# A change to a kernel

A Trainium2 kernel in Tile for eight cores. Each change is traced through the code before it is run; then its result is given, and at the end why.

## The reference

~~~python
import numpy as np
import jax
import jax.numpy as jnp
def _softmax(x, axis=-1):
    return jax.nn.softmax(x, axis=axis)
def _gelu(x):
    return jax.nn.gelu(x, approximate=True)
def _silu(x):
    return jax.nn.silu(x)
def _sigmoid(x):
    return jax.nn.sigmoid(x)
def _layernorm(x, axis=-1, eps=1e-5):
    m = jnp.mean(x, axis=axis, keepdims=True)
    v = jnp.var(x, axis=axis, keepdims=True)
    return (x - m) / jnp.sqrt(v + eps)
def _scatter_add(tgt, idx, src, axis=0):
    return tgt.at[idx].add(src)
def _segment_sum(src, seg, n):
    return jax.ops.segment_sum(src, seg, n)
kernel_name = 'mk_adj_preln_d2_adj_512_3db684'
def setup_float32(seed: int = 0):
    np.random.seed(seed)
    _w = jnp.asarray
    def _rec_inputs():
        import jax
        import jax.numpy as jnp
        _gk = jax.random.key(0)
        x = -0.0005207 + 1.001 * jax.random.normal(jax.random.fold_in(_gk, 1), (4096, 512), jnp.float32)
        _w = (1.0 + jnp.arange(4096, dtype=jnp.float32)) ** -0.5
        _w = _w / _w.mean()
        _pij = jnp.clip(0.00195312 * _w[:, None] * _w[None, :], 0.0, 1.0)
        _a = jax.random.uniform(jax.random.fold_in(_gk, 2), (4096, 4096)) < _pij
        _a = jnp.logical_or(_a, jnp.eye(4096, dtype=bool))
        _af = _a.astype(jnp.float32)
        adj = _af
        return x, adj
    x, adj = _rec_inputs()
    def _L0_gnn_setup():
        import jax, jax.numpy as jnp
        import numpy as np
        N = 4096
        IN = 512
        H = 8
        D = 64
        EDGE_PROB = 0.01
        key = jax.random.key(0)
        kx, ka, kw, ko, kd = jax.random.split(key, 5)
        x = jax.random.normal(kx, (N, IN), dtype=jnp.float32)
        adj = (jax.random.uniform(ka, (N, N)) < EDGE_PROB).astype(jnp.float32)
        adj = jnp.maximum(adj, jnp.eye(N, dtype=jnp.float32))
        W = jax.random.normal(kw, (H, IN, D), dtype=jnp.float32) * (1.0 / np.sqrt(IN))
        a_origin = jax.random.normal(ko, (H, D), dtype=jnp.float32) * 0.1
        a_dst = jax.random.normal(kd, (H, D), dtype=jnp.float32) * 0.1
        return {'x': x, 'adj': adj, 'W': W, 'a_origin': a_origin, 'a_dst': a_dst}
    _L0_gnn_all = _L0_gnn_setup()
    _L0_gnn_in = {k: v for k, v in _L0_gnn_all.items() if k in ('W', 'a_origin', 'a_dst', )}
    del _L0_gnn_all
    def _L1_gnn_setup():
        import jax, jax.numpy as jnp
        import numpy as np
        N = 4096
        INPUT_DIM = 512
        KEY_DIM = 64
        OUT_DIM = 512
        N_HEADS = 8
        def _xavier_normal(key, shape, gain):
            fan_in, fan_out = (shape[-2], shape[-1])
            std = gain * (2.0 / (fan_in + fan_out)) ** 0.5
            return jax.random.normal(key, shape, dtype=jnp.float32) * std
        key = jax.random.key(0)
        kx, ka, kk, kq, kv, ko = jax.random.split(key, 6)
        gain = 2.0 ** 0.5
        node_matrix = jax.random.normal(kx, (N, INPUT_DIM), dtype=jnp.float32)
        adjacency_matrix = jax.random.randint(ka, (N, N), 0, 2).astype(jnp.float32)
        Wks = _xavier_normal(kk, (N_HEADS, INPUT_DIM, KEY_DIM), gain)
        Wqs = _xavier_normal(kq, (N_HEADS, INPUT_DIM, KEY_DIM), gain)
        Wvs = _xavier_normal(kv, (N_HEADS, INPUT_DIM, KEY_DIM), gain)
        Wo = _xavier_normal(ko, (N_HEADS, KEY_DIM, OUT_DIM), gain)
        return {'node_matrix': node_matrix, 'adjacency_matrix': adjacency_matrix, 'Wks': Wks, 'Wqs': Wqs, 'Wvs': Wvs, 'Wo': Wo}
    _L1_gnn_all = _L1_gnn_setup()
    _L1_gnn_in = {k: v for k, v in _L1_gnn_all.items() if k in ('Wks', 'Wqs', 'Wvs', 'Wo', )}
    del _L1_gnn_all
    return {
        "x": x,
        "adj": adj,
        "L0_gnn_W": _L0_gnn_in["W"],
        "L0_gnn_a_origin": _L0_gnn_in["a_origin"],
        "L0_gnn_a_dst": _L0_gnn_in["a_dst"],
        "L1_gnn_Wks": _L1_gnn_in["Wks"],
        "L1_gnn_Wqs": _L1_gnn_in["Wqs"],
        "L1_gnn_Wvs": _L1_gnn_in["Wvs"],
        "L1_gnn_Wo": _L1_gnn_in["Wo"],
    }
def reference_float32(x, adj, L0_gnn_W, L0_gnn_a_origin, L0_gnn_a_dst, L1_gnn_Wks, L1_gnn_Wqs, L1_gnn_Wvs, L1_gnn_Wo):
    import jax
    import jax.numpy as jnp
    def _L0_gnn_ref(x, adj, W, a_origin, a_dst):
        import jax, jax.numpy as jnp
        import numpy as np
        N = 4096
        IN = 512
        H = 8
        D = 64
        EDGE_PROB = 0.01
        mx = jnp.einsum('nf,hfd->hnd', x, W)
        s_i = jnp.einsum('hnd,hd->hn', mx, a_origin)
        t_j = jnp.einsum('hnd,hd->hn', mx, a_dst)
        logits = s_i[:, :, None] + t_j[:, None, :]
        neg_inf = jnp.finfo(logits.dtype).min
        masked = jnp.where(adj[None] > 0, logits, neg_inf)
        attn = jax.nn.softmax(masked, axis=-1)
        out_h = jnp.einsum('hij,hjd->hid', attn, mx)
        return jnp.transpose(out_h, (1, 0, 2)).reshape(N, H * D)
    def _L1_gnn_ref(node_matrix, adjacency_matrix, Wks, Wqs, Wvs, Wo):
        import jax, jax.numpy as jnp
        import numpy as np
        N = 4096
        INPUT_DIM = 512
        KEY_DIM = 64
        OUT_DIM = 512
        N_HEADS = 8
        def _xavier_normal(key, shape, gain):
            fan_in, fan_out = (shape[-2], shape[-1])
            std = gain * (2.0 / (fan_in + fan_out)) ** 0.5
            return jax.random.normal(key, shape, dtype=jnp.float32) * std
        n = adjacency_matrix.shape[0]
        adj = jnp.maximum(adjacency_matrix, jnp.eye(n, dtype=adjacency_matrix.dtype))
        keys = jnp.einsum('nj,hjk->hnk', node_matrix, Wks)
        queries = jnp.einsum('nj,hjk->hnk', node_matrix, Wqs)
        values = jnp.einsum('nj,hjk->hnk', node_matrix, Wvs)
        key_dim = Wks.shape[-1]
        atts = jnp.einsum('hqk,hmk->hqm', queries, keys) / key_dim ** 0.5
        atts = atts - 1e+16 * (1.0 - adj)[None, :, :]
        atts = jax.nn.softmax(atts, axis=-1)
        return jnp.einsum('hqm,hmk,hko->qo', atts, values, Wo)
    h = jnp.maximum(_layernorm(x, axis=-1), 0.0)
    x = x + _L0_gnn_ref(h, adj, L0_gnn_W, L0_gnn_a_origin, L0_gnn_a_dst)
    h = jnp.maximum(_layernorm(x, axis=-1), 0.0)
    x = x + _L1_gnn_ref(h, adj, L1_gnn_Wks, L1_gnn_Wqs, L1_gnn_Wvs, L1_gnn_Wo)
    return x
_drawn_inputs = setup_float32
def setup_float32(seed=0):
    import zlib
    import numpy as np
    out = dict(_drawn_inputs(seed))
    spreads = {}
    factors = {}
    for name, (base, spread) in spreads.items():
        noise = np.random.default_rng([zlib.crc32(name.encode()), seed]).standard_normal(out[name].shape)
        drawn = base * np.exp(spread * noise) if base else spread * noise
        out[name] = jnp.asarray(drawn.astype(out[name].dtype))
    for name, factor in factors.items():
        out[name] = (out[name] * factor).astype(out[name].dtype)
    return out
def setup_inputs():
    return {k: jnp.asarray(v).astype(jnp.bfloat16) for k, v in setup_float32(0).items()}
def reference(**inputs):
    out = reference_float32(**{k: v.astype(jnp.float32) for k, v in inputs.items()})
    return jax.tree.map(lambda v: v.astype(jnp.bfloat16), out)
~~~

## The kernel

This version passes the check below.

~~~python
from contextlib import ExitStack
import concourse.bass as bass
from concourse import mybir
from concourse.masks import make_identity
from concourse.replica_groups import CoreAddress, get_dma_mask_from_physical, logical_to_physical_core_id
BF = mybir.dt.bfloat16
F32 = mybir.dt.float32
U32 = mybir.dt.uint32
I32 = mybir.dt.int32
ALU = mybir.AluOpType
ACT = mybir.ActivationFunctionType
AX = mybir.AxisListType
ENG = mybir.EngineType
GROUPS = [list(range(8))]
ROUND = 12582912.0
NT = 4
START = ((0, 4, 6), (0, 0, 6), (0, 0, 6), (0, 0, 5))
NS = (9, 9, 8, 8)
OFF = (0, NS[0], NS[0] + NS[1], NS[0] + NS[1] + NS[2])
NSUM = sum(NS)
PARTS = ((0, 16), (16, 24), (24, 32))
AW = 130
KVW = 512 + 8 * 65
def input_shard_spec():
    return {}
def kernel(tc, ins, outs):
    nc = tc.nc
    x, adj, out = ins["x"], ins["adj"], outs[0]
    W0, a_dst = ins["L0_gnn_W"], ins["L0_gnn_a_dst"]
    Wk, Wq, Wv, Wo = (ins["L1_gnn_" + n] for n in ("Wks", "Wqs", "Wvs", "Wo"))
    pid = nc.sync.partition_id()
    adjTd = [nc.dram_tensor(f"adjTd{t}", [4097, AW], BF) for t in range(NT)]
    kvd = nc.dram_tensor("kvd", [4097, KVW], BF)
    outd = nc.dram_tensor("outd", [NT, 8, 128, 512], BF)
    nc.scalar.preload_act_table_set("natural_log_exp_and_others")
    with tc.sbuf_pool(name="keep", bufs=1) as kp, tc.sbuf_pool(name="work", bufs=2) as wp, \
            tc.psum_pool(name="ps", bufs=2) as pp, tc.manual_schedule(engines={ENG.SP, ENG.Pool}), ExitStack() as ctx:
        xt = kp.tile([128, NT, 512], BF, name="xt")
        nc.sync.dma_start(out=xt[:], in_=x[:].rearrange("(k t c) f -> c k t f", t=NT, c=8)[bass.ds(pid, 1)])
        ab = kp.tile([128, 8, 64], BF, name="ab")
        nc.scalar.dma_start(out=ab[:], in_=a_dst[:].rearrange('h d -> (h d)').unsqueeze(0).to_broadcast([128, 512]))
        w0 = kp.tile([128, 8, 4, 64], BF, name="w0")
        nc.sync.dma_start(out=w0[:], in_=W0[:].rearrange("h (p k) d -> p h k d", k=4))
        zrow = kp.tile([1, KVW], BF, name="zrow")
        nc.vector.memset(zrow[:], 0.0)
        nc.sync.dma_start(out=kvd[0:1, :], in_=zrow[:])
        for t in range(NT):
            nc.scalar.dma_start(out=adjTd[t][0:1, :], in_=zrow[:, 0:AW])
        ident = kp.tile([128, AW], BF, name="ident")
        nc.vector.memset(ident[:, 128:AW], 1.0)
        make_identity(nc, ident[:, 0:128])
        idn = ident[:, 0:128]
        eps = kp.tile([128, 1], F32, name="eps")
        nc.vector.memset(eps[:], 1e-5)
        early = tc.sbuf_pool(name="early", bufs=1)
        ep = early.__enter__()
        adjn = ep.tile([128, NT, 4096], BF, name="adjn")
        av = adj[:].rearrange("(k t c) j -> c k t j", t=NT, c=8)
        for t in range(NT):
            nc.sync.dma_start(out=adjn[:, t, :], in_=av[bass.ds(pid, 1), :, t, :])
        G = kp.tile([128, NT, 520], BF, name="G")
        Gall = [kp.tile([128, 8, 520], BF, name=f"Gall{t}") for t in range(NT)]
        KV = kp.tile([128, NT, KVW], BF, name="KV")
        adjT = kp.tile([128, NT, 32, AW], BF, name="adjT")
        x1 = kp.tile([128, NT, 512], F32, name="x1")
        QT = kp.tile([128, 4, 512], BF, name="QT")
        masks = kp.tile([128, NSUM, AW], BF, name="masks")
        idx_m = kp.tile([128, NSUM], I32, name="idx_m")
        idx_kv = kp.tile([128, NSUM], I32, name="idx_kv")
        tri = ep.tile([128, 128], BF, name="tri")
        nc.gpsimd.memset(tri[:], 1.0)
        nc.gpsimd.affine_select(out=tri[:], in_=tri[:], pattern=[[1, 128]], compare_op=ALU.is_gt, fill=0.0, base=0, channel_multiplier=-1)
        slots = ep.tile([128, max(NS)], BF, name="slots")
        nc.gpsimd.iota(slots[:], pattern=[[1, max(NS)]], base=0, channel_multiplier=0, allow_small_or_imprecise_dtypes=True)
        iok = ep.tile([128, 1], F32, name="iok")
        nc.gpsimd.iota(iok[:], pattern=[[0, 1]], base=0, channel_multiplier=1, allow_small_or_imprecise_dtypes=True)
        ikt = ep.tile([128, 32], BF, name="ikt")
        nc.gpsimd.iota(ikt[:], pattern=[[1, 32]], base=1, channel_multiplier=0, allow_small_or_imprecise_dtypes=True)
        onesm = ep.tile([128, 128], BF, name="onesm")
        nc.gpsimd.memset(onesm[:], 1.0)
        ioa = ep.tile([128, 128, 32], BF, name="ioa")
        nc.gpsimd.iota(ioa[:], pattern=[[1, 128], [0, 32]], base=0, channel_multiplier=0, allow_small_or_imprecise_dtypes=True)
        onesf = ep.tile([128, 32], F32, name="onesf")
        nc.gpsimd.memset(onesf[:], 1.0)
        nc.gpsimd.memset(KV[:, :, 512:].rearrange("p t (h e) -> p t h e", e=65)[:, :, :, 64:65], 1.0)
        cc_cm = tc.collective(
            replica_groups=GROUPS,
            shared_outs=[g[:] for g in Gall] + [kvd[:], outd[:]],
            sems=3 * NT,
        )
        cc = cc_cm.__enter__()
        def ln_stats(srcs):
            n = len(srcs)
            mv = wp.tile([128, n, 2], F32, name="mv")
            for i, s in enumerate(srcs):
                st = wp.tile([128, 6], F32, name="st")
                nc.vector.bn_stats(out=st[:], in_=s)
                nc.vector.bn_aggr(out=mv[:, i, :], in_=st[:])
            rs = wp.tile([128, n, 2], F32, name="rs")
            nc.scalar.activation(rs[:, :, 0], mv[:, :, 1], ACT.Ln, bias=eps[:])
            nc.scalar.activation(rs[:, :, 0], rs[:, :, 0], ACT.Exp, scale=-0.5)
            nc.vector.scalar_tensor_tensor(out=rs[:, :, 1], in0=mv[:, :, 0], scalar=-1.0, in1=rs[:, :, 0], op0=ALU.mult, op1=ALU.mult)
            return rs
        def norm_T(src, rs, hT):
            hn = wp.tile([128, 512], BF, name="hn")
            nc.vector.tensor_scalar(out=hn[:], in0=src, scalar1=rs[:, 0:1], scalar2=rs[:, 1:2], op0=ALU.mult, op1=ALU.add)
            pt = pp.tile([128, 4, 128], BF, name="pt", tag="tr")
            hv = hn[:].rearrange("q (i k) -> q k i", k=4)
            for k in range(4):
                nc.tensor.transpose(pt[:, k, :], hv[:, k, :], idn)
            nc.scalar.activation(hT, pt[:], ACT.Relu)
        rs0 = ln_stats([xt[:, t, :] for t in range(NT)])
        wtmp = wp.tile([128, 8, 4, 64], BF, name="wtmp", bufs=1)
        nc.vector.tensor_tensor(out=wtmp[:], in0=w0[:], in1=ab[:].unsqueeze(2).to_broadcast([128, 8, 4, 64]), op=ALU.mult)
        wa = kp.tile([128, 4, 8], BF, name="wa")
        waf = wp.tile([128, 8, 4], F32, name="waf", bufs=1)
        nc.vector.tensor_reduce(out=waf[:], in_=wtmp[:], op=ALU.add, axis=AX.X)
        nc.vector.tensor_copy(wa[:], waf[:].rearrange("p h k -> p k h"))
        for t in range(NT):
            hT0 = wp.tile([128, 4, 128], BF, name="hT0")
            norm_T(xt[:, t, :], rs0[:, t, :], hT0[:])
            pt8 = pp.tile([128, 1, 8], F32, name="pt8", tag="tr")
            for k in range(4):
                nc.tensor.matmul(pt8[:, 0, 0:8], hT0[:, k, :], wa[:, k, :], start=(k == 0), stop=(k == 3))
            pm = pp.tile([128, 8, 64], F32, name="pm", tag="tr")
            for k in range(4):
                nc.tensor.matmul(pm[:], hT0[:, k, :], w0[:, :, k, :], start=(k == 0), stop=(k == 3))
            nc.scalar.activation(G[:, t, 512:520], pt8[:, 0, 0:8], ACT.Exp)
            nc.vector.tensor_tensor(
                out=G[:, t, 0:512].rearrange("p (h d) -> p h d", h=8), in0=pm[:],
                in1=G[:, t, 512:520].unsqueeze(2).to_broadcast([128, 8, 64]), op=ALU.mult)
            n = cc.remote_dma_broadcast_einops(Gall[t][:], G[:, t, :], remote_sem=cc.sems[t], repeat="R p f -> S p R f")
            cc.wait_inc(cc.sems[t], n, acquire=[Gall[t][:]])
        wk = kp.tile([128, 8, 4, 64], BF, name="wk")
        wqp = kp.tile([128, 4, 8, 64], BF, name="wqp")
        wv = kp.tile([128, 8, 4, 64], BF, name="wv")
        wo = kp.tile([128, 4, 512], BF, name="wo")
        weights = (
            (wk, Wk[:].rearrange("h (p k) d -> p h k d", k=4)), (wv, Wv[:].rearrange("h (p k) d -> p h k d", k=4)),
            (wqp, Wq[:].rearrange("h (p k) d -> p k h d", k=4)), (wo, Wo[:].rearrange("(p two) d o -> (two d) p o", two=2)))
        a4 = adjn[:].rearrange("q t (k kt) -> q t kt k", kt=32)
        EVAC = ("sv", "ssv", "sssv", "s")
        lists = [dict() for _ in range(NT)]
        def transpose_adj(t, g0=0, g1=6):
            for g in range(g0, g1):
                k0 = 6 * g
                nk = min(6, 32 - k0)
                spare = t < 2 and g % 3 == 2
                pt = pp.tile([128, 2, 512], F32, name="pta", tag="acc2" if spare else "s", bufs=1 if spare else 2)
                for u in range(nk):
                    nc.tensor.matmul(pt[:, u // 3, (u % 3) * AW:(u % 3 + 1) * AW], a4[:, t, k0 + u, :], ident[:], start=True, stop=True)
                if nk == 6:
                    src = pt[:, :, 0:3 * AW]
                    dst = adjT[:, t, k0:k0 + 6, :].rearrange("p (b u) q -> p b (u q)", b=2)
                else:
                    src = pt[:, 0, 0:nk * AW]
                    dst = adjT[:, t, k0:k0 + nk, :].rearrange("p u q -> p (u q)")
                e = EVAC[t][g % len(EVAC[t])]
                if e == "s":
                    nc.scalar.copy(dst, src)
                else:
                    (nc.vector if e == "v" else nc.gpsimd).tensor_copy(dst, src)
        def store_adj(t):
            nc.sync.dma_start(out=adjTd[t][1:, :].rearrange("(k kt) q -> k kt q", kt=32), in_=adjT[:, t, :, :])
        def load_weight(n):
            nc.sync.dma_start(out=weights[n][0][:], in_=weights[n][1])
        def list_counts(t):
            L = lists[t]
            fl = L["fl"] = ep.tile([128, 32], F32, name="fl", bufs=2)
            nc.vector.tensor_scalar(out=fl[:], in0=adjT[:, t, :, 128], scalar1=1.0, scalar2=None, op0=ALU.min)
            inc = L["inc"] = ep.tile([128, 32], F32, name="inc", bufs=2)
            tot = ep.tile([128, 3], BF, name="tot", bufs=2)
            for u, (a, b) in enumerate(PARTS):
                nc.vector.tensor_tensor_scan(out=inc[:, a:b], data0=onesf[:, a:b], data1=fl[:, a:b], initial=0.0, op0=ALU.mult, op1=ALU.add)
                nc.vector.tensor_copy(tot[:, u:u + 1], inc[:, b - 1:b])
            pb = pp.tile([128, 6], F32, name="pb", tag="tr")
            nc.tensor.matmul(pb[:, 0:3], tri[:], tot[:], start=True, stop=True)
            nc.tensor.matmul(pb[:, 3:6], onesm[:], tot[:], start=True, stop=True)
            base = L["base"] = ep.tile([128, 6], F32, name="base", bufs=2)
            nc.vector.tensor_copy(base[:], pb[:])
            for u in range(2):
                nc.vector.tensor_scalar(out=base[:, 3 + u:4 + u], in0=base[:, 3 + u:4 + u], scalar1=128.0 * START[t][u + 1], scalar2=None, op0=ALU.max)
                nc.vector.tensor_tensor(out=base[:, u + 1:u + 2], in0=base[:, u + 1:u + 2], in1=base[:, 3 + u:4 + u], op=ALU.add)
                nc.vector.tensor_tensor(out=base[:, 4 + u:5 + u], in0=base[:, 4 + u:5 + u], in1=base[:, 3 + u:4 + u], op=ALU.add)
        def list_slots(t):
            L = lists[t]
            fl, inc, base = L["fl"], L["inc"], L["base"]
            pos = ep.tile([128, 32], F32, name="pos", bufs=2)
            for u, (a, b) in enumerate(PARTS):
                nc.vector.scalar_tensor_tensor(out=pos[:, a:b], in0=inc[:, a:b], scalar=base[:, u:u + 1], in1=fl[:, a:b], op0=ALU.add, op1=ALU.mult)
            nc.vector.tensor_scalar(out=pos[:], in0=pos[:], scalar1=-1.0, scalar2=None, op0=ALU.add)
            hi = ep.tile([128, 32], F32, name="hi", bufs=2)
            nc.vector.tensor_scalar(out=hi[:], in0=pos[:], scalar1=-63.75, scalar2=1.0 / 128, op0=ALU.add, op1=ALU.mult)
            nc.vector.tensor_scalar(out=hi[:], in0=hi[:], scalar1=ROUND, scalar2=-ROUND, op0=ALU.add, op1=ALU.add)
            lo = ep.tile([128, 32], BF, name="lo", bufs=2)
            nc.vector.scalar_tensor_tensor(out=lo[:], in0=hi[:], scalar=-128.0, in1=pos[:], op0=ALU.mult, op1=ALU.add)
            hib = ep.tile([128, 32], BF, name="hib", bufs=2)
            nc.vector.tensor_copy(hib[:], hi[:])
            ns = NS[t]
            oneh = ep.tile([128, 32, max(NS)], BF, name="oneh", bufs=2)
            nc.vector.tensor_tensor(out=oneh[:, :, 0:ns], in0=hib[:].unsqueeze(2).to_broadcast([128, 32, ns]),
                                    in1=slots[:, 0:ns].unsqueeze(1).to_broadcast([128, 32, ns]), op=ALU.is_equal)
            rhs = L["rhs"] = ep.tile([128, 32, 2, max(NS)], BF, name="rhs", bufs=2)
            nc.vector.tensor_scalar(out=rhs[:, :, 0, 0:ns], in0=oneh[:, :, 0:ns], scalar1=iok[:], scalar2=None, op0=ALU.mult)
            nc.vector.tensor_tensor(out=rhs[:, :, 1, 0:ns], in0=oneh[:, :, 0:ns], in1=ikt[:].unsqueeze(2).to_broadcast([128, 32, ns]), op=ALU.mult)
            oh = L["oh"] = ep.tile([128, 128, 32], BF, name="oh", bufs=2)
            nc.vector.tensor_tensor(out=oh[:], in0=lo[:].unsqueeze(1).to_broadcast([128, 128, 32]), in1=ioa[:], op=ALU.is_equal)
        def list_keys(t):
            ns, oh, rhs = NS[t], lists[t]["oh"], lists[t]["rhs"]
            pl = pp.tile([128, 2, max(NS)], F32, name="pl", tag="tr")
            for kt in range(32):
                nc.tensor.matmul(pl[:, :, 0:ns], oh[:, :, kt], rhs[:, kt, :, 0:ns], start=(kt == 0), stop=(kt == 31))
            li = ep.tile([128, max(NS)], F32, name="li", bufs=2)
            nc.vector.tensor_copy(li[:, 0:ns], pl[:, 1, 0:ns])
            c = slice(OFF[t], OFF[t] + ns)
            nc.vector.scalar_tensor_tensor(out=idx_m[:, c], in0=pl[:, 0, 0:ns], scalar=32.0, in1=li[:, 0:ns], op0=ALU.mult, op1=ALU.add)
            nc.vector.scalar_tensor_tensor(out=li[:, 0:ns], in0=li[:, 0:ns], scalar=128.0, in1=pl[:, 0, 0:ns], op0=ALU.mult, op1=ALU.add)
            nc.vector.tensor_scalar(out=idx_kv[:, c], in0=li[:, 0:ns], scalar1=-127.0, scalar2=0.0, op0=ALU.add, op1=ALU.max)
        def gather_masks(t):
            for c in range(NS[t]):
                i = OFF[t] + c
                nc.gpsimd.indirect_dma_start(
                    out=masks[:, i, :], out_offset=None, in_=adjTd[t][:],
                    in_offset=bass.IndirectOffsetOnAxis(ap=idx_m[:, i:i + 1].bitcast(U32), axis=0))
        accs, hTs = {}, {}
        def aggregate(t, k0, k1):
            if k0 == 0:
                accs[t] = pp.tile([128, 2, 512], F32, name="acc", tag="s" if t % 2 else "acc2", bufs=2 if t % 2 else 1)
            for kt in range(k0, k1):
                l = adjT[:, t, kt, 0:128]
                g = Gall[kt // 8]
                nc.tensor.matmul(accs[t][:, 0, :], l, g[:, kt % 8, 0:512], start=(kt == 0), stop=(kt == 31))
                nc.tensor.matmul(accs[t][:, 1, 0:8], l, g[:, kt % 8, 512:520], start=(kt == 0), stop=(kt == 31))
        def residual(t):
            acc = accs.pop(t)
            rd = wp.tile([128, 8], F32, name="rd")
            nc.vector.reciprocal(rd[:], acc[:, 1, 0:8])
            x1t = x1[:, t, :]
            nc.vector.tensor_tensor(out=x1t.rearrange("p (h d) -> p h d", h=8), in0=acc[:, 0, :].rearrange("p (h d) -> p h d", h=8),
                                    in1=rd[:].unsqueeze(2).to_broadcast([128, 8, 64]), op=ALU.mult)
            nc.vector.tensor_tensor(out=x1t, in0=x1t, in1=xt[:, t, :], op=ALU.add)
            return ln_stats([x1t])
        def normed(t, rs):
            hTs[t] = wp.tile([128, 4, 128], BF, name="hT")
            norm_T(x1[:, t, :], rs[:, 0, :], hTs[t][:])
        def project_qkv(t):
            hT = hTs.pop(t)
            pkv = pp.tile([128, 2, 512], F32, name="pkv", tag="s")
            for u, w in enumerate((wk, wv)):
                for k in range(4):
                    nc.tensor.matmul(pkv[:, u, :], hT[:, k, :], w[:, :, k, :], start=(k == 0), stop=(k == 3))
            nc.scalar.copy(KV[:, t, 0:512], pkv[:, 0, :])
            nc.vector.tensor_copy(KV[:, t, 512:].rearrange("p (h e) -> p h e", e=65)[:, :, 0:64], pkv[:, 1, :].rearrange("p (h d) -> p h d", h=8))
            dst = kvd[1 + 1024 * t:1025 + 1024 * t, :].rearrange("(R p) f -> R p f", R=8)
            n = cc.remote_dma_broadcast_einops(dst, KV[:, t, :], remote_sem=cc.sems[NT + t], repeat="R p f -> S R p f")
            cc.wait_inc(cc.sems[NT + t], n, acquire=[dst])
            pq = pp.tile([128, 4, 128], F32, name="pq", tag="tr")
            for p in range(4):
                for k in range(4):
                    nc.tensor.matmul(pq[:, p, :], wqp[:, k, 2 * p:2 * p + 2, :].rearrange("p h d -> p (h d)"), hT[:, k, :], start=(k == 0), stop=(k == 3))
            nc.scalar.copy(QT[:, :, t * 128:(t + 1) * 128], pq[:])
        order = tc.manual_schedule(engines={ENG.PE})
        order.__enter__()
        transpose_adj(0)
        transpose_adj(1)
        store_adj(1)
        store_adj(0)
        list_counts(0)
        list_slots(0)
        transpose_adj(2)
        store_adj(2)
        for n in range(4):
            load_weight(n)
        list_counts(1)
        list_slots(1)
        aggregate(0, 0, 8)
        list_keys(0)
        gather_masks(0)
        transpose_adj(3, 0, 3)
        list_counts(2)
        aggregate(0, 8, 12)
        transpose_adj(3, 3, 6)
        store_adj(3)
        aggregate(0, 12, 16)
        list_keys(1)
        gather_masks(1)
        list_slots(2)
        list_counts(3)
        aggregate(0, 16, 32)
        list_slots(3)
        rs = residual(0)
        aggregate(1, 0, 8)
        list_keys(2)
        aggregate(1, 8, 15)
        normed(0, rs)
        aggregate(1, 15, 19)
        project_qkv(0)
        gather_masks(2)
        aggregate(1, 19, 24)
        list_keys(3)
        aggregate(1, 24, 32)
        early.__exit__(None, None, None)
        rs = residual(1)
        aggregate(2, 0, 15)
        normed(1, rs)
        aggregate(2, 15, 19)
        project_qkv(1)
        gather_masks(3)
        aggregate(2, 19, 32)
        def send(cc, t, Y):
            sem = cc.sems[2 * NT + t]
            for arm in tc.SwitchCoreId([ENG.Pool, ENG.SP], n=128):
                lead = arm.logical - arm.logical % 8
                phys = [logical_to_physical_core_id(lead + r, arm.node_id_4) for r in range(8)]
                root = CoreAddress.from_physical(phys[0])
                engines = [get_dma_mask_from_physical(p, phys[0]) for p in phys]
                me = arm.logical % 8
                cc.remote_dma(outd[t, me], Y[:], remote_sem=sem, pid=root.pnc, routing_id=root.rid, dma_engine_mask=engines[me])
                if me == 0:
                    cc.wait_inc(sem, sum(m.bit_count() for m in engines), acquire=[outd[t]])
                    nc.sync.dma_start(out=out[:].rearrange("(k t r) f -> t r k f", t=NT, r=8)[t], in_=outd[t])
        seq = [(t, c) for t, c0, c1 in ((0, 0, 6), (1, 0, 9), (0, 6, 9), (2, 0, 8), (3, 0, 8)) for c in range(c0, c1)]
        N = len(seq)
        AHEAD = 9
        ap_ = ctx.enter_context(tc.sbuf_pool(name="att", bufs=3))
        gp = ctx.enter_context(tc.sbuf_pool(name="gat", bufs=AHEAD + 5))
        ends0 = max(i for i in range(N) if seq[i][0] == 0)
        ends = {max(i for i in range(N) if seq[i][0] == t): t for t in range(NT)}
        kvs, kTs, Pms, avs, os_, Ys, ready = {}, {}, {}, {}, {}, {}, {}
        part = wp.tile([128, 2, 260], F32, name="part", bufs=1)
        def slot(i):
            return OFF[seq[i][0]] + seq[i][1]
        def gather(i):
            kvs[i] = gp.tile([128, KVW], BF, name="kv")
            nc.gpsimd.indirect_dma_start(
                out=kvs[i][:], out_offset=None, in_=kvd[0:1 + 128 * PARTS[max(u for u in range(3) if seq[i][1] >= START[seq[i][0]][u])][1], :],
                in_offset=bass.IndirectOffsetOnAxis(ap=idx_kv[:, slot(i):slot(i) + 1].bitcast(U32), axis=0))
        def keys(i):
            pt = pp.tile([128, 4, 128], BF, name="ptk", tag="tr")
            for p in range(4):
                nc.tensor.transpose(pt[:, p, :], kvs[i][:, p * 128:(p + 1) * 128], idn)
            kTs[i] = ap_.tile([128, 4, 128], BF, name="kT")
            nc.vector.tensor_copy(kTs[i][:], pt[:])
        def scores(i):
            t = seq[i][0]
            kT = kTs.pop(i)
            s = pp.tile([128, 2, 4, 128], F32, name="s", tag="s")
            for p in range(4):
                for u in range(2):
                    nc.tensor.matmul(s[:, u, p, :], kT[64 * u:64 * u + 64, p, :], QT[64 * u:64 * u + 64, p, t * 128:(t + 1) * 128], start=True, stop=True)
            P = ap_.tile([128, 8, 128], BF, name="P")
            nc.scalar.activation(P[:], s[:].rearrange("k u p q -> k (u p) q"), ACT.Exp, scale=0.125)
            Pms[i] = ap_.tile([128, 2, 4, 128], BF, name="Pm", bufs=5)
            nc.vector.tensor_tensor(out=Pms[i][:].rearrange("k u p q -> k (u p) q"), in0=P[:],
                                    in1=masks[:, slot(i), 0:128].unsqueeze(1).to_broadcast([128, 8, 128]), op=ALU.mult)
        def first(i):
            return i == 0 or (seq[i - 1][0] != seq[i][0])
        def last(i):
            return i == N - 1 or (seq[i + 1][0] != seq[i][0])
        def values(i):
            t = seq[i][0]
            if first(i):
                avs[t] = pp.tile([128, 2, 512], F32, name="av", tag="acc2", bufs=1)
            accv = avs[t][:, :, 0:260].rearrange("p b (h e) -> p b h e", e=65)
            Pm, kv = Pms.pop(i), kvs.pop(i)
            for h in range(8):
                nc.tensor.matmul(accv[:, h // 4, h % 4, :], Pm[:, h % 2, h // 2, :], kv[:, 512 + 65 * h:577 + 65 * h],
                                 start=(first(i) and h % 4 == 0), stop=last(i), skip_group_check=True)
            if last(i) and t == 0:
                if i < ends0:
                    nc.vector.tensor_copy(part[:], avs.pop(t)[:, :, 0:260])
        def norm(t):
            acc = avs.pop(t)
            sums = ap_.tile([128, 2, 260], F32, name="sums", bufs=2)
            if t == 0:
                nc.vector.tensor_tensor(out=sums[:], in0=acc[:, :, 0:260], in1=part[:], op=ALU.add)
            else:
                nc.scalar.copy(sums[:, 0, :], acc[:, 0, 0:260])
                nc.vector.tensor_copy(sums[:, 1, :], acc[:, 1, 0:260])
            sv = sums[:].rearrange("p b (h e) -> p (b h) e", e=65)
            rd = wp.tile([128, 8], F32, name="rd1")
            nc.vector.reciprocal(rd[:], sv[:, :, 64])
            os_[t] = ap_.tile([128, 8, 64], BF, name="o", bufs=2)
            nc.vector.tensor_tensor(out=os_[t][:], in0=sv[:, :, 0:64], in1=rd[:].unsqueeze(2).to_broadcast([128, 8, 64]), op=ALU.mult)
        def norm_T1(t):
            pt = pp.tile([128, 4, 128], BF, name="pto", tag="tr")
            of = os_[t][:].rearrange("q h d -> q (h d)")
            for p in range(4):
                nc.tensor.transpose(pt[:, p, :], of[:, p * 128:(p + 1) * 128], idn)
            os_[t] = ap_.tile([128, 4, 128], BF, name="oT", bufs=2)
            nc.scalar.copy(os_[t][:], pt[:])
        def project(t):
            oT = os_.pop(t)
            py = pp.tile([128, 512], F32, name="py", tag="tr")
            for p in range(4):
                nc.tensor.matmul(py[:], oT[:, p, :], wo[:, p, :], start=(p == 0), stop=(p == 3))
            Ys[t] = ap_.tile([128, 512], BF, name="Y", bufs=2)
            nc.vector.tensor_tensor(out=Ys[t][:], in0=py[:], in1=x1[:, t, :], op=ALU.add)
        todo, after, state = [], {}, dict(hold=False, g=0, k=0)
        def gathers(n):
            while state["g"] < min(n, N):
                gather(state["g"])
                state["g"] += 1
        def transposed(n):
            while state["k"] < min(n, N):
                keys(state["k"])
                state["k"] += 1
        def step(i):
            transposed(i + 2)
            if i < N:
                scores(i)
                todo.append(i)
            if state["hold"]:
                state["hold"] = False
            else:
                while len(todo) > 2 or (todo and i >= N):
                    j = todo.pop(0)
                    values(j)
                    if j in ends:
                        norm(ends[j])
                        d = 2 if i < N else 1
                        after[i + d] = (norm_T1, ends[j])
                        after[i + 2 * d] = (project, ends[j])
                    if last(j):
                        state["hold"] = i < N
                        break
            if i in after:
                stage, t = after.pop(i)
                stage(t)
                if stage is project:
                    ready[t] = i
            for t in list(Ys):
                if i >= ready[t] + (2 if i + AHEAD >= N else 2 + AHEAD):
                    send(cc, t, Ys.pop(t))
        rs = residual(2)
        aggregate(3, 0, 15)
        normed(2, rs)
        aggregate(3, 15, 19)
        gathers(START[0][1])
        project_qkv(2)
        aggregate(3, 19, 30)
        transposed(2)
        aggregate(3, 30, 32)
        rs = residual(3)
        gathers(AHEAD)
        for i in range(3):
            step(i)
        normed(3, rs)
        project_qkv(3)
        i = 3
        while i < N or todo or after or Ys:
            gathers(i + AHEAD + 1)
            step(i)
            i += 1
        order.__exit__(None, None, None)
        cc_cm.__exit__(None, None, None)
~~~

## The check

Each version is built for the chip and then run in the instruction-level simulator with its race detector on. The run must end, and the outputs must be finite and agree with the reference within bounds. A version can fail by a data race, a semaphore race, a deadlock, NaN or inf, wrong values, a read of memory that it has not written, or a refusal by the build. The simulator fills memory that was never written with NaN and refuses most reads of bytes that still belong to an earlier tile. Tile gives a tile its slot at its first write; tiles of one tag take their slots in the order in which the code first writes them, while other ready work may be reordered; a deadlock over slots is found when the kernel is built.

## Change 1, to the kernel above

~~~diff
--- before.py
+++ after.py
@@ -14,7 +14,7 @@
 GROUPS = [list(range(8))]
 ROUND = 12582912.0
 NT = 4
-START = ((0, 4, 6), (0, 0, 6), (0, 0, 6), (0, 0, 5))
+START = ((0, 4, 6), (0, 4, 6), (0, 0, 6), (0, 0, 5))
 NS = (9, 9, 8, 8)
 OFF = (0, NS[0], NS[0] + NS[1], NS[0] + NS[1] + NS[2])
 NSUM = sum(NS)
@@ -31,7 +31,8 @@
     pid = nc.sync.partition_id()
     adjTd = [nc.dram_tensor(f"adjTd{t}", [4097, AW], BF) for t in range(NT)]
     kvd = nc.dram_tensor("kvd", [4097, KVW], BF)
-    outd = nc.dram_tensor("outd", [NT, 8, 128, 512], BF)
+    outd = nc.dram_tensor("outd", [NT - 1, 8, 128, 512], BF)
+    outl = nc.dram_tensor("outl", [2, 8, 128, 256], BF)
     nc.scalar.preload_act_table_set("natural_log_exp_and_others")
     with tc.sbuf_pool(name="keep", bufs=1) as kp, tc.sbuf_pool(name="work", bufs=2) as wp, \
             tc.psum_pool(name="ps", bufs=2) as pp, tc.manual_schedule(engines={ENG.SP, ENG.Pool}), ExitStack() as ctx:
@@ -85,8 +86,8 @@
         nc.gpsimd.memset(KV[:, :, 512:].rearrange("p t (h e) -> p t h e", e=65)[:, :, :, 64:65], 1.0)
         cc_cm = tc.collective(
             replica_groups=GROUPS,
-            shared_outs=[g[:] for g in Gall] + [kvd[:], outd[:]],
-            sems=3 * NT,
+            shared_outs=[g[:] for g in Gall] + [kvd[:], outd[:], outl[:]],
+            sems=3 * NT + 1,
         )
         cc = cc_cm.__enter__()
         def ln_stats(srcs):
@@ -139,7 +140,7 @@
             (wk, Wk[:].rearrange("h (p k) d -> p h k d", k=4)), (wv, Wv[:].rearrange("h (p k) d -> p h k d", k=4)),
             (wqp, Wq[:].rearrange("h (p k) d -> p k h d", k=4)), (wo, Wo[:].rearrange("(p two) d o -> (two d) p o", two=2)))
         a4 = adjn[:].rearrange("q t (k kt) -> q t kt k", kt=32)
-        EVAC = ("sv", "ssv", "sssv", "s")
+        EVAC = ("sv", "sv", "ssv", "s")
         lists = [dict() for _ in range(NT)]
         def transpose_adj(t, g0=0, g1=6):
             for g in range(g0, g1):
@@ -272,26 +273,26 @@
         for n in range(4):
             load_weight(n)
         list_counts(1)
+        transpose_adj(3, 0, 2)
         list_slots(1)
-        aggregate(0, 0, 8)
+        for g in range(2, 6):
+            aggregate(0, 2 * g - 4, 2 * g - 2)
+            transpose_adj(3, g, g + 1)
+        store_adj(3)
         list_keys(0)
         gather_masks(0)
-        transpose_adj(3, 0, 3)
         list_counts(2)
-        aggregate(0, 8, 12)
-        transpose_adj(3, 3, 6)
-        store_adj(3)
-        aggregate(0, 12, 16)
+        aggregate(0, 8, 20)
+        list_slots(2)
         list_keys(1)
         gather_masks(1)
-        list_slots(2)
         list_counts(3)
-        aggregate(0, 16, 32)
+        aggregate(0, 20, 32)
+        rs = residual(0)
         list_slots(3)
-        rs = residual(0)
-        aggregate(1, 0, 8)
+        aggregate(1, 0, 6)
         list_keys(2)
-        aggregate(1, 8, 15)
+        aggregate(1, 6, 15)
         normed(0, rs)
         aggregate(1, 15, 19)
         project_qkv(0)
@@ -307,21 +308,23 @@
         project_qkv(1)
         gather_masks(3)
         aggregate(2, 19, 32)
-        def send(cc, t, Y):
-            sem = cc.sems[2 * NT + t]
+        outv = out[:].rearrange("(k t r) f -> t r k f", t=NT, r=8)
+        def send(cc, t, pieces):
             for arm in tc.SwitchCoreId([ENG.Pool, ENG.SP], n=128):
                 lead = arm.logical - arm.logical % 8
                 phys = [logical_to_physical_core_id(lead + r, arm.node_id_4) for r in range(8)]
                 root = CoreAddress.from_physical(phys[0])
                 engines = [get_dma_mask_from_physical(p, phys[0]) for p in phys]
                 me = arm.logical % 8
-                cc.remote_dma(outd[t, me], Y[:], remote_sem=sem, pid=root.pnc, routing_id=root.rid, dma_engine_mask=engines[me])
+                for Y, dst, sem, _ in pieces:
+                    cc.remote_dma(dst[me], Y[:], remote_sem=sem, pid=root.pnc, routing_id=root.rid, dma_engine_mask=engines[me])
                 if me == 0:
-                    cc.wait_inc(sem, sum(m.bit_count() for m in engines), acquire=[outd[t]])
-                    nc.sync.dma_start(out=out[:].rearrange("(k t r) f -> t r k f", t=NT, r=8)[t], in_=outd[t])
-        seq = [(t, c) for t, c0, c1 in ((0, 0, 6), (1, 0, 9), (0, 6, 9), (2, 0, 8), (3, 0, 8)) for c in range(c0, c1)]
+                    for _, dst, sem, o in pieces:
+                        cc.wait_inc(sem, sum(m.bit_count() for m in engines), acquire=[dst])
+                        nc.sync.dma_start(out=o, in_=dst)
+        seq = [(t, c) for t, c0, c1 in ((0, 0, 4), (1, 0, 9), (0, 4, 9), (2, 0, 8), (3, 0, 8)) for c in range(c0, c1)]
         N = len(seq)
-        AHEAD = 9
+        AHEAD = 11
         ap_ = ctx.enter_context(tc.sbuf_pool(name="att", bufs=3))
         gp = ctx.enter_context(tc.sbuf_pool(name="gat", bufs=AHEAD + 5))
         ends0 = max(i for i in range(N) if seq[i][0] == 0)
@@ -368,20 +371,40 @@
                                  start=(first(i) and h % 4 == 0), stop=last(i), skip_group_check=True)
             if last(i) and t == 0:
                 if i < ends0:
-                    nc.vector.tensor_copy(part[:], avs.pop(t)[:, :, 0:260])
+                    nc.scalar.copy(part[:], avs.pop(t)[:, :, 0:260])
         def norm(t):
             acc = avs.pop(t)
             sums = ap_.tile([128, 2, 260], F32, name="sums", bufs=2)
             if t == 0:
                 nc.vector.tensor_tensor(out=sums[:], in0=acc[:, :, 0:260], in1=part[:], op=ALU.add)
             else:
-                nc.scalar.copy(sums[:, 0, :], acc[:, 0, 0:260])
-                nc.vector.tensor_copy(sums[:, 1, :], acc[:, 1, 0:260])
+                nc.scalar.copy(sums[:], acc[:, :, 0:260])
             sv = sums[:].rearrange("p b (h e) -> p (b h) e", e=65)
             rd = wp.tile([128, 8], F32, name="rd1")
             nc.vector.reciprocal(rd[:], sv[:, :, 64])
             os_[t] = ap_.tile([128, 8, 64], BF, name="o", bufs=2)
             nc.vector.tensor_tensor(out=os_[t][:], in0=sv[:, :, 0:64], in1=rd[:].unsqueeze(2).to_broadcast([128, 8, 64]), op=ALU.mult)
+        def finish(t):
+            acc = avs.pop(t)
+            py = pp.tile([128, 2, 512], F32, name="pyl", tag="s")
+            oT = ap_.tile([128, 4, 128], BF, name="oT", bufs=2)
+            for u in range(2):
+                sv = acc[:, u, 0:260].rearrange("p (h e) -> p h e", e=65)
+                rd = wp.tile([128, 4], F32, name="rdl")
+                nc.vector.reciprocal(rd[:], sv[:, :, 64])
+                o = ap_.tile([128, 4, 64], BF, name="ol", bufs=2)
+                nc.vector.tensor_tensor(out=o[:], in0=sv[:, :, 0:64], in1=rd[:].unsqueeze(2).to_broadcast([128, 4, 64]), op=ALU.mult)
+                pt = pp.tile([128, 2, 128], BF, name="ptl", tag="tr")
+                of = o[:].rearrange("q h d -> q (h d)")
+                for p in range(2):
+                    nc.tensor.transpose(pt[:, p, :], of[:, p * 128:(p + 1) * 128], idn)
+                nc.scalar.copy(oT[:, 2 * u:2 * u + 2, :], pt[:])
+            for v in range(2):
+                for p in range(4):
+                    nc.tensor.matmul(py[:, v, 0:256], oT[:, p, :], wo[:, p, 256 * v:256 * v + 256], start=(p == 0), stop=(p == 3))
+                Y = ap_.tile([128, 256], BF, name="Yl", bufs=2)
+                nc.vector.tensor_tensor(out=Y[:], in0=py[:, v, 0:256], in1=x1[:, t, 256 * v:256 * v + 256], op=ALU.add)
+                Ys[t, v] = Y
         def norm_T1(t):
             pt = pp.tile([128, 4, 128], BF, name="pto", tag="tr")
             of = os_[t][:].rearrange("q h d -> q (h d)")
@@ -417,10 +440,13 @@
                     j = todo.pop(0)
                     values(j)
                     if j in ends:
+                        if j == N - 1:
+                            finish(ends[j])
+                            send(cc, ends[j], [(Ys.pop((ends[j], v)), outl[v], cc.sems[3 * NT - 1 + v], outv[ends[j]][:, :, 256 * v:256 * v + 256]) for v in range(2)])
+                            break
                         norm(ends[j])
-                        d = 2 if i < N else 1
-                        after[i + d] = (norm_T1, ends[j])
-                        after[i + 2 * d] = (project, ends[j])
+                        after[i + 2] = (norm_T1, ends[j])
+                        after[i + 4] = (project, ends[j])
                     if last(j):
                         state["hold"] = i < N
                         break
@@ -431,20 +457,20 @@
                     ready[t] = i
             for t in list(Ys):
                 if i >= ready[t] + (2 if i + AHEAD >= N else 2 + AHEAD):
-                    send(cc, t, Ys.pop(t))
+                    send(cc, t, [(Ys.pop(t), outd[t], cc.sems[2 * NT + t], outv[t])])
         rs = residual(2)
         aggregate(3, 0, 15)
         normed(2, rs)
         aggregate(3, 15, 19)
-        gathers(START[0][1])
+        gathers(8)
         project_qkv(2)
         aggregate(3, 19, 30)
         transposed(2)
         aggregate(3, 30, 32)
         rs = residual(3)
-        gathers(AHEAD)
         for i in range(3):
             step(i)
+        gathers(13)
         normed(3, rs)
         project_qkv(3)
         i = 3
~~~

### Trace

1. Hunks, in order.
- `START[1]` becomes (0,4,6): slot bases of tile 1 and the row range of its gathers.
- `outd` shrinks to 3 tiles; `outl` [2,8,128,256] is added; semaphores go from 12 to 13; `shared_outs` gains `outl`.
- `EVAC`: which engine evacuates the tile 1 and tile 2 transposes.
- The order of `transpose_adj(3)`, `aggregate(0)`, `list_*` and `residual(0)` changes.
- `send` takes a list of pieces.
- `seq` splits tile 0 as 4+5; `AHEAD` is 11, so the `kv` tag has 16 buffers.
- `part` and `sums` are copied by ScalarE. New `finish` uses tags "s" and "tr", with SBUF tiles `rdl`, `ol`, `oT`, `Yl`.
- `step` handles the last tile itself. `gathers(8)` stands before `project_qkv(2)`; `gathers(13)` stands after three steps and before `project_qkv(3)`.

2. START for tile 1. In `list_counts`, column 3 becomes max(tot0, 512), and column 1 adds that. Column 4 becomes max(tot1 + column 3, 768), and column 2 adds it. So part 1 starts at or above 512 and part 2 at or above 768. Slots 0-3 hold only part 0, slots 4-5 at most parts 0-1, and slots 6-8 may hold part 2. Is 9 × 128 = 1152 enough? The degree law gives roughly 530, 215 and 215 keys, so part 2 ends near 980. The `max` lines close this.

3. Reordered lists. `oh` and `rhs` have two buffers. `list_slots(2)` follows `list_keys(0)`, and `list_slots(3)` follows `list_keys(1)`, so each third tile finds its predecessor already consumed in program order. The new loop runs g=2..5 with `aggregate(0, 0, 2)`, (2,4), (4,6), (6,8); the next call is `aggregate(0, 8, 20)`, then (20,32). kt 0..31 are covered once, with start at 0 and stop at 31. `transpose_adj(3, 0, 2)` plus g=2..5 covers groups 0..5 before `store_adj(3)`. These transposes use tag "s" while `acc` 0 is in "acc2".

4. EVAC. Only "s" and "v" occur, so GpSimd never meets PSUM.

5. send. Does any semaphore serve two streams? Tiles 0..2 use `cc.sems[8..10]`; the last uses `3 * NT - 1 + v` = 11 and 12, and 13 semaphores exist. `outd[t]` is used for t=0..2. `outl[v]` [8,128,256] matches `outv[3][:, :, 256v:256v+256]`, also [8,128,256]. Each semaphore has one waiter with one total, so the piece split is consistent.

6. finish. `pyl` [128,2,512] fp32 is two banks in tag "s"; `ptl` fits tag "tr". PSUM is 2×2 + 1×2 + 2×1 = 8 banks. Each `tensor_tensor` has one PSUM input (`sv` or `py`) and one SBUF input. Both halves of `oT` are written before the v loop reads p=0..3. The two output groups lie in different banks. `j == N - 1` breaks after sending, so the integer loop over `Ys` never sees a tuple key.

7. Space. In bytes per partition: keep about 128,370, work about 12,800, att about 31,810, gat 16 × 2064 = 33,024. The sum is about 206,000 against about 208 KiB, so it fits by about 7,000.

8. Early gathers. The new `seq` has indices 0..3 = (0,0..3), 4..12 = (1,0..8), 13..17 = (0,4..8). `gathers(8)` issues (0,0..3) and (1,0..3). Every c is below 4, so u=0 and the source is `kvd[0:2049]`: zero row plus KV tiles 0 and 1, already acquired by `project_qkv(0)` and `(1)`. That one is sound, and it is why START[1][1] became 4.

9. `gathers(13)`. It issues indices 8..12 = (1,4), (1,5), (1,6), (1,7), (1,8). For c=4 and 5, `max(u ... c >= START[1][u])` gives u=1 and rows 0..3072, KV tiles 0..2; `project_qkv(2)` has run. For c=6, 7, 8 it gives u=2, `PARTS[2][1]` = 32, and the source is `kvd[0:4097]`.

10. Who writes rows 3073..4096 before that read? `dst = kvd[1 + 1024 * t:1025 + 1024 * t, :]` with t=3 covers exactly them, and it is issued only in `project_qkv(3)`, printed two lines after `gathers(13)`. `cc.wait_inc(cc.sems[NT + t], n, acquire=[dst])` for t=3 is there too. No earlier line writes these rows; the zero store touches only `kvd[0:1]`.

11. Do the indices really reach those rows? `idx_kv` is 128·(kt+1) + k − 127 = 1 + 128·kt + k. Part 2 is kt=24..31, giving rows 3073..4096, and it fills tile 1's slots from position 768 on, that is slot 6 and onward, with about 215 keys. Slots 6 and 7 therefore hold real tile 3 rows.

12. Could a dependency pull the gather behind the tile 3 write? Dependencies run from earlier accesses to later ones in the traced order; here the read is earlier, so it can only delay the later local write. Pool and SP are also under `manual_schedule`. In the version before, `gathers(9)` at this place reached only (0,0..5) and (1,0..2), all with u at most 1; u=2 gathers came after `project_qkv(3)`.

13. Consequence. A core's own tile 3 slice cannot have been sent when its gather runs, and `normed(3, rs)` is still to come. The rows are unwritten DRAM, filled with NaN. The `kv` tiles would later carry that into `keys(10)` and `values(10)`. Beside this, another core's broadcast of tile 3 is not ordered with this core's gather, so a race on `kvd` exists as well. A peer running ahead fills only its own slice.

14. Weighing. The read of never-written `kvd` rows happens on any schedule, at the gather itself. The cross-core race on the same rows is second: it shows only when the remote write lands or is compared. NaN in the output is third, a result of the first. The forecast is a failure by an unwritten read, with the race as the main alternative report.

Verdict before the run: it reads memory that it has not written, or goes out of bounds (chance of passing: 4 in 100).

### Result

The version produced NaN or inf.

~~~text
concourse.bass_interp.WorkerFailure: Worker process crashed during simulation: 1 (exit code 1), 2 (exit code 1), 5 (exit code 1), 8 (exit code 1)
Worker 1 raised bass_rust.NonfiniteError: kvd has 132096 nan elements, 100% of the runs that the gather moves
(The other workers' errors are in this exception's `raised`, and on stderr.)
~~~

## Trying a fix

Steps 9 to 13 found it: the message's 132096 elements are 128 rows of `KVW` = 1032, a whole slot of unwritten rows, likely (1,6), index 10. Before `project_qkv(3)` only indices below 10 may be gathered; stopping there keeps (1,4) and (1,5) early.

~~~diff
--- before.py
+++ after.py
@@ -471,5 +471,5 @@
         for i in range(3):
             step(i)
-        gathers(13)
+        gathers(10)
         normed(3, rs)
         project_qkv(3)
~~~

Indices 8 and 9 read at most `kvd[0:3073]`, written and acquired by then. The loop's first `gathers(i + AHEAD + 1)` issues indices 10 to 14 after `project_qkv(3)`, which acquires the last rows; 15 gathers fit the 16 `kv` buffers. The hidden risk is the later code, `finish` and the two-piece `send`, which the stopped run had not reached; its keys, semaphores 11 and 12, banks and buffer counts add up. Chance of passing: 90 in 100.

The patched version passed the check.

The run confirms that the unwritten read is gone and that nothing behind it fails; it was not run on a chip. The patch cures the fault and gives up three early gathers, (1,6) to (1,8). "only indices below 10 may be gathered" is too strict: (0,4) and (0,5), indices 13 and 14, also stop at row 3072, but `gathers` cannot skip to them. Moving `gathers(13)` below `project_qkv(3)` would also serve (not run), giving up (1,4) and (1,5) as well.

## Why change 1 failed

A gather must be written after the `cc.wait_inc` that names its rows in `acquire=`. The call only declares a count; this core's later accesses to those rows wait for it and its earlier ones do not, so nothing holds a gather written above it. Before the change `gathers(AHEAD)` stopped at index 8, (1,2), whose source ends at row 3072.

A chip would be harmed: the gather is ordered ahead of this core's own tile 3 write, so for the rows of that slice at least it would take old DRAM contents into attention (not run).

The trace in hindsight. The forecast was right as to cause: steps 9 to 11 decided it, by finding the u=2 gathers, the later writer and the index arithmetic. Recounted: 1 + 128·24 = 3073, the space sum is about 206,000 bytes of about 208 KiB, and PSUM is 8 banks. The run reported the unwritten rows as NaN in `kvd` at the gather, before any output; the verdict's alternative, going out of bounds, was not what happened. The key counts in step 2 were estimates; a gather with all 128 rows unwritten fits them. The cross-core race of step 13 was not reported; the patched version lacks it, since its u=2 gathers follow `project_qkv(3)`. Doubts on `finish`, `send` and space are settled by the patched version, which keeps all three as the change left them, for the simulator only.

To carry over. When a change moves a prefetch or reorders the sequence it walks, list every item it now issues with the source rows of each, and check that the write and its `cc.wait_inc` for those rows stand earlier in the code.
